# A change to a kernel

A Trainium2 kernel in raw Bass. Each change is traced through the code before it is run; then its result is given, and at the end why.

## The inputs

From the reference program:

~~~python
kernel_name = 'mk_adaln_attn_ffn_d1_seqx_r4_9fc849'
~~~

The reference program's inputs, by name, type and shape:

~~~text
x: float32 [8, 512, 256]
itok_B_0_7: int32 [8]
L0_cond_weight: float32 [8, 256, 256]
L0_cond_bias: float32 [8, 256]
L0_attn_W_Q: float32 [256, 256]
L0_attn_W_K: float32 [256, 256]
L0_attn_W_V: float32 [256, 256]
L0_attn_W_o: float32 [256, 256]
L0_cond2_wi: float32 [1024, 256]
L0_cond2_wo: float32 [256, 1024]
L0_cond2_common_wi_a: float32 [16, 256]
L0_cond2_common_wi_b: float32 [1024, 16]
L0_cond2_common_wo_a: float32 [16, 1024]
L0_cond2_common_wo_b: float32 [256, 16]
L0_cond2_experts_wi_a: float32 [8, 16, 256]
L0_cond2_experts_wi_b: float32 [8, 1024, 16]
L0_cond2_experts_wo_a: float32 [8, 16, 1024]
L0_cond2_experts_wo_b: float32 [8, 256, 16]
L0_ffn_w1: float32 [8, 256, 512]
L0_ffn_b1: float32 [8, 512]
L0_ffn_w2: float32 [8, 512, 512]
L0_ffn_b2: float32 [8, 512]
L0_ffn_w3: float32 [8, 512, 256]
L0_ffn_b3: float32 [8, 256]
L0_ffn_gate_w: float32 [256, 8]
L0_ffn_gate_b: float32 [8]
~~~

## The kernel

This version passes the check below. Parts that the changes do not touch are left out, as marked.

~~~python
from contextlib import ExitStack
import concourse.bass as bass
from concourse import mybir
F32 = mybir.dt.float32
F32R = mybir.dt.float32r
BF16 = mybir.dt.bfloat16
I32 = mybir.dt.int32
U32 = mybir.dt.uint32
ALU = mybir.AluOpType
ACT = mybir.ActivationFunctionType
AX = mybir.AxisListType
P = 128
B, S, D = 8, 512, 256
KD = D // P
TB = S // P
HEADS, DH = 16, 16
STRIP = 64
HC = HEADS * STRIP // P
PART = 32
# ... lines 20 to 23 left out
NE = 8
H = 512
KH = H // P
NT = B * TB
ROW = D + NE
AHEAD = 4
HIT_GROUP = NT // 4
TILES = (2 * B * S + NE * (P - 1)) // P
TW = TILES + TILES % 2
ROUTE_REST = 3240
BIG = 1.0e30
W1_AT, W2_AT, W3_AT = 0, KD * H, KD * H + KH * H
# ... lines 36 to 42 stand in the diff
UNITS = TB * HEADS
PAIR = 2
T_LAG, PV_LAG = 1, 2
INV_LAG, RT_LAG, NORM_LAG = 1, 2, 3
STEPS = UNITS // PAIR + NORM_LAG
def units_at(step):
    def units(n):
        return range(PAIR * n, PAIR * n + PAIR) if 0 <= PAIR * n < UNITS else ()
# ... lines 51 to 58 stand in the diff
           [(None, 0)] + [(("x1", t2), 0) for t2 in range(TB // 2)] +
           [(("h", t), piece) for t in range(TB) for piece in range(H_PIECES)] +
           [(("next", o), k) for o in range(KD) for k in range(KD)] +
           [(("ht", k), 0) for k in range(KD)] + [(("gate", 0), 0), (("softmax", 0), 0)])
# ... lines 63 to 67 left out
def opening(attends, feeds):
# ... lines 69 to 80 left out
def psum_plan(attends, feeds, leads):
# ... lines 82 to 95 left out
    for step in range(STEPS):
        ss, ts, pvs, _, rt, _ = units_at(step) if attends else ((), (), (), None, None, None)
# ... lines 98 to 106 left out
        for pv in pvs:
# ... lines 108 to 111 left out
class Round:
    first_plan, first_uses = psum_plan(True, False, True)
    full_plan, full_uses = psum_plan(True, True, True)
    end_plan, end_uses = psum_plan(True, True, False)
    last_plan, last_uses = psum_plan(False, True, False)
    def __init__(self, b):
        first, end, last = (isinstance(b, int) and b == i for i in (0, B - 1, B))
        self.n = b
        self.b = None if last else b
        self.p = None if first else b - 1
        self.leads = not end and not last
        self.plan = (Round.first_plan if first else Round.end_plan if end else Round.last_plan if last
                     else Round.full_plan)
        self.opening = opening(not last, not first)
    def filler(self, step):
        return filler_at(step, self.p is not None, self.leads)
    def start(self, i, more=0):
        if isinstance(self.n, int) and self.n == 0:
            return more
        if isinstance(self.n, int) and self.n == B:
            return Round.total(i) - Round.last_uses[i] + more
        return self.n * Round.full_uses[i] + (Round.first_uses[i] - Round.full_uses[i] + more)
    @staticmethod
    def total(i):
        return Round.first_uses[i] + (B - 2) * Round.full_uses[i] + Round.end_uses[i] + Round.last_uses[i]
def build_kernel(nc, xT, x_cond_w, x_cond_b, itok, wq, wk, wv, wo, wi_t, wo_t, lora_c, lora_e,
# ... lines 138 to 144 left out
    with outer:
        def sb(name, shape, dt, ctx=outer):
            return ctx.enter_context(nc.sbuf_tensor(name, shape, dt))
        def sem(name):
            return outer.enter_context(nc.semaphore(name))
        bank = [outer.enter_context(nc.psum_tensor(f"bank{i}", [P, 512], F32)) for i in range(8)]
# ... lines 151 to 177 stand in the diff
        wq_raw = sb("wq_raw", [P, KD, D], F32, part_a)
        wk_sb = sb("wk_sb", [P, KD, D], F32, part_a)
        wv_sb = sb("wv_sb", [P, KD, D], F32, part_a)
        wo_sb = sb("wo_sb", [P, KD, D], F32, part_a)
        sel_sb = sb("sel_sb", [P, 4, 4, P], F32R, part_a)
        nmax = sb("nmax", [P, 8], F32, part_a)
        rsum = sb("rsum", [P, 2, HEADS], F32, part_a)
# ... lines 185 to 197 left out
        with ExitStack() as shared:
            parts = sb("parts", [P, KD, 4, S], F32R, shared)
        hid_high = sb("hid_high", [P, KF, S], F32R, part_a)
# ... lines 201 to 206 stand in the diff
            x1t = sb("x1t", [P, KD, S], F32, shared)
        ht_sb = sb("ht_sb", [P, KD, S], F32, part_a)
        gw_sb = sb("gw_sb", [P, KD, NE], F32, part_a)
        glog = sb("glog", [P, TB, NE], F32, part_a)
        gmax = sb("gmax", [P, TB], F32, part_a)
        gexp = sb("gexp", [P, TB, NE], F32, part_a)
        gsum = sb("gsum", [P, TB], F32, part_a)
        ginv = sb("ginv", [P, TB], F32, part_a)
# ... lines 215 to 221 stand in the diff
        run_e = sb("run_e", [1, NE], I32)
        run_end = sb("run_end", [1, NE], I32)
        gather_id = sb("gather_id", [P, TILES], U32)
        scatter_id = sb("scatter_id", [P, TILES], U32)
        with ExitStack() as route:
# ... lines 227 to 229 left out
            rk = sb("rk", [P, NT, NE], F32, route)
            lg2 = sb("lg2", [P, NT, NE], F32, route)
            hot = [sb(f"hot{c}", [P, NT, NE], F32, route) for c in range(2)]
            hots = sb("hots", [P, NT, NE], BF16, route)
# ... lines 234 to 239 stand in the diff
            s_j = sb("s_j", [P, 2, NT], F32, route)
            s_i = sb("s_i", [P, 2, NT], I32, route)
            hit_r = sb("hit_r", [P, 2, HIT_GROUP, P], F32R, route)
            hit_j = sb("hit_j", [P, 2, HIT_GROUP, TW], F32, route)
            hit_v = sb("hit_v", [P, 2, HIT_GROUP, TW], F32R, route)
            ids_f = sb("ids_f", [P, TILES], F32, route)
# ... lines 246 to 261 stand in the diff
        gid = sb("gid", [P, 1], U32)
        sid = sb("sid", [P, 1], U32)
        wsel = sb("wsel", [P, TILES], F32)
# ... lines 265 to 275 left out
        b1_sb = sb("b1_sb", [P, NE, H], F32)
        b2_sb = sb("b2_sb", [P, NE, H], F32)
        b3_sb = sb("b3_sb", [P, NE, D], F32)
        full = [sem(f"bank{i}_filled") for i in range(8)]
        free = [sem(f"bank{i}_drained") for i in range(8)]
# ... lines 281 to 301 left out
        s_vzero = sem("s_vzero")
# ... lines 303 to 306 left out
        s_rchain = sem("s_rchain")
        s_rconst = sem("s_rconst")
# ... lines 309 to 314 left out
        s_route = sem("s_route")
        s_wpiece = sem("s_wpiece")
        s_whigh = sem("s_whigh")
# ... lines 318 to 323 stand in the diff
        s_xg = sem("s_xg")
        s_wsel = sem("s_wsel")
        s_xh = sem("s_xh")
# ... lines 327 to 337 left out
        BX, BT1, BT2, BL1, BL2, BL3 = 0, 1, 2, 3, 4, 5
        block = outer.enter_context(nc.Block())
        def filled(eng, name, rd):
            i, k = rd.plan[name]
            eng.wait_ge(full[i], rd.start(i, k + 1))
        def drained(eng, name, rd):
            i, k = rd.plan[name]
            eng.wait_ge(free[i], rd.start(i, k + 2))
        def vacant(eng, name, rd, after=()):
            least = {rd.plan[name][0]: rd.plan[name][1] + 1}
            for other in after:
                i, k = rd.plan[other]
                least[i] = max(least.get(i, 0), k + 2)
            for i, v in least.items():
                eng.wait_ge(free[i], rd.start(i, v))
        def at(name, rd):
            return bank[rd.plan[name][0]]
        def done(ins, name, rd):
            ins.then_inc(full[rd.plan[name][0]], 1)
        def taken(ins, name, rd):
            ins.then_inc(free[rd.plan[name][0]], 1)
# ... lines 359 to 369 left out
        def _(sp):
# ... lines 371 to 401 left out
            def turn(rd, last=False):
# ... lines 403 to 419 left out
                if rd.b is not None and not last:
                    if rd.p is None:
                        wait_for(rd, full, conds[-1:], [v_read])
                        wait_for(rd, free, conds, v_cond)
                    else:
                        for i, v_full, v_free in v_led:
                            sp.wait_ge(full[i], v_full)
                            sp.sem_inc(s_tick, 1)
                            sp.wait_ge(free[i], v_free)
                            sp.sem_inc(s_tick, 1)
                    load_in(b1_, e_next)
                if rd.p is not None:
                    if rd.b is not None:
                        wait_for(rd, free, x1ts, v_x1t)
                        load_res(rd.b)
                        wait_for(rd, full, folds, v_fold)
                        load_lora(e)
                    wait_for(rd, free, x1s, v_x1)
# ... lines 438 to 448 left out
            sp.dma_start(mask_f[:, :], maskd).then_inc(s_const, 16)
            sp.dma_start(sel_f[:, :, :, :], sel).then_inc(s_sel_f, 16)
            sp.dma_start(wo_sb[:, :, :], wo).then_inc(s_mid, 16)
# ... lines 452 to 457 left out
            sp.dma_start(gw_sb[:, :, :], gate_w).then_inc(s_mid, 16)
            sp.dma_start(gb_sb[:, :], gate_b.partition_broadcast(P)).then_inc(s_mid, 16)
            turn(Round(0))
# ... lines 461 to 480 stand in the diff
            sp.wait_ge(s_wsplit, 32 * NE * W_PIECES)
# ... lines 482 to 487 stand in the diff
                    sp.wait_ge(full[BL3], v_out)
                    sp.sem_inc(s_tick, 1)
                if r >= 1:
                    sp.wait_ge(s_w, 16 * r)
                sp.dma_start(wst[:, (r + 1) % W_SLOTS, :, :].bitcast(F32),
                             wsplit[bass.ds(e_run, 1), :, :, :].rearrange("o p h n -> (o p) h n")).then_inc(s_w, 16)
            sp.wait_ge(s_w, 16 * NE)
            sp.wait_ge(s_add, 16 * TILES)
        @block.tensor
        def _(pe):
            for i in range(8):
                pe.sem_inc(free[i], 1)
            def mm(*a, **k):
                return nc.tensor.matmul(*a, **k)
            def product(rd, n, piece=None):
# ... lines 503 to 518 left out
                elif what in ("q", "k"):
                    if n == ("q", 0) and p is not None:
                        for i in LEAD_BANKS:
                            pe.wait_ge(free[i], rd.start(i, 1))
# ... lines 523 to 554 left out
                elif what == "x1t":
                    if m == 0:
                        pe.wait_ge(free[PV_BANK], rd.start(PV_BANK, 1))
# ... lines 558 to 606 left out
            def turn(rd):
# ... lines 608 to 617 left out
                for step in range(STEPS):
# ... lines 619 to 623 left out
                    ss, ts, pvs, _, rt, _ = units_at(step)
# ... lines 625 to 644 left out
                    if rt is not None:
                        n = ("rt", rt)
                        pe.wait_ge(s_rrep, b * TB + (rt + 1))
                        vacant(pe, n, rd)
                        for k in range(KD):
                            ins = nc.tensor.transpose(at(n, rd)[:, k * P:(k + 1) * P],
                                                      rrep[:, k * P:(k + 1) * P], id_f[:, :])
# ... lines 652 to 671 stand in the diff
            with pe.Fori(1, B - 1) as b:
                turn(Round(b))
            turn(Round(B - 1))
            turn(Round(B))
            pe.wait_ge(s_ohot, 1)
            pe.wait_ge(s_rconst, 16 * N_RC)
            pe.wait_ge(free[PRE_BANK], before_b[PRE_BANK] + 1)
# ... lines 679 to 685 left out
            ins.then_inc(full[PRE_BANK], 1)
            pe.wait_ge(free[ID_BANK], before_b[ID_BANK] + 1)
            for n in range(2 * NT // HIT_GROUP):
                pe.wait_ge(s_hit_r, n + 1)
                pe.wait_ge(s_hit_v, n + 1)
                for t in range(HIT_GROUP):
                    ins = mm(bank[ID_BANK][:, 0:TW], hit_r[:, n % 2, t, :], hit_v[:, n % 2, t, :],
# ... lines 693 to 705 stand in the diff
                pe.wait_ge(s_xg, 16 * j + 16)
                pe.wait_ge(free[BX], up(BX, j))
                for k in range(KD):
                    ins = nc.tensor.transpose(bank[BX][:, k * P:(k + 1) * P], xg[:, k * P:(k + 1) * P], id_f[:, :])
                ins.then_inc(full[BX], 1)
            def g_trans(j, g, s_g, bt):
                pe.wait_ge(s_g, j + 1)
                pe.wait_ge(free[bt], up(bt, j))
                for k in range(KH):
                    ins = nc.tensor.transpose(bank[bt][:, k * P:(k + 1) * P], g[:, k * P:(k + 1) * P], id_f[:, :])
                ins.then_inc(full[bt], 1)
            def dense(dst, high, low, where, first, width, ks):
                for k in range(ks):
                    cols = slice(first + k * width, first + (k + 1) * width)
                    w_h, w_l = (wst[:, bass.ds(where, 1), part, cols].rearrange("p o n -> p (o n)") for part in (0, 1))
                    mm(dst, high[:, k, :], w_h, start=(k == 0), stop=False)
# ... lines 722 to 732 stand in the diff
                dense(bank[BL2][:, :], g1t_high, g1t_low, where, W2_AT, H, KH).then_inc(full[BL2], 1)
            def layer3(j, where):
                pe.wait_ge(free[BT2], up(BT2, j) + 1)
# ... lines 736 to 766 stand in the diff
                if what == "cond" or what == "next" and piece == KD - 1:
                    if m == 0:
                        act.wait_ge(s_in, b * 48 + (48 if what == "cond" else 96))
                    filled(act, n, rd)
                    ins = nc.scalar.activation(cond[:, m, :], at(n, rd)[:, :], ACT.Identity, bias=bc_sb[:, m:m + 1])
                elif what in ("q", "k"):
                    filled(act, n, rd)
                    nc.scalar.copy(parts[:, m, 0 if what == "q" else 2, :], at(n, rd)[:, :]).then_inc(s_hi, 1)
# ... lines 775 to 783 stand in the diff
                elif what == "x1t":
                    drained(act, n, rd)
                    nc.scalar.copy(x_high[:, m, :], x1t[:, m, :]).then_inc(s_x_high, 1)
                    return
                elif what in ("fold_i", "fold_o"):
# ... lines 789 to 793 left out
                    nc.scalar.copy(dst, at(n, rd)[:, :]).then_inc(s_eff_high, 1)
                    return
                elif what == "hid" and piece in (None, KD - 1):
                    filled(act, n, rd)
                    nc.scalar.activation(hid_high[:, m, :], at(n, rd)[:, :], ACT.Relu).then_inc(s_hid_high, 1)
# ... lines 799 to 814 left out
            def turn(rd):
                b, p = rd.b, rd.p
                for n in rd.opening:
                    if p is None and n == ("q", 0):
                        act.wait_ge(s_const, 16 * N_CONST)
                        nc.scalar.copy(id_b[:, :], id_f[:, :])
                        nc.scalar.copy(mask_b[:, :], mask_f[:, :]).then_inc(s_idb, 1)
                        act.wait_ge(s_vzero, 1)
                    if p is None and n == ("qs", 0):
# ... lines 824 to 829 stand in the diff
                        if n_fill is not None:
                            take(rd, n_fill, piece)
                        continue
                    ss, ts, _, _, rt, _ = units_at(step)
                    for s in ss:
                        i, h = divmod(s, HEADS)
                        n = ("s", s)
                        act.wait_ge(s_max, b * UNITS + (s + 1))
# ... lines 838 to 854 stand in the diff
                        if rt > 0:
                            drained(act, ("pv", rt - 1), rd)
                        taken(nc.scalar.copy(rt_sb[:, :], at(n, rd)[:, 0:D]), n, rd)
# ... lines 858 to 869 left out
            def high(j, i, dst, n, s_high):
                act.wait_ge(full[i], fl(i, j))
                nc.scalar.copy(dst[:, :, :].rearrange("p k t -> p (k t)"), bank[i][:, 0:n]).then_inc(s_high, 1)
            def step(p, has):
# ... lines 874 to 892 left out
        def _(dve):
            V = nc.vector
            dve.wait_ge(s_const, 16 * N_CONST)
            V.tensor_scalar(wq_raw[:, :, :].rearrange("p k n -> p (k n)"), wq_raw[:, :, :].rearrange("p k n -> p (k n)"),
                            DH ** -0.5, None, ALU.mult).then_inc(s_prep, 1)
# ... lines 898 to 914 left out
            def take(rd, n, piece=None):
                what, m = n
                b, p = rd.b, rd.p
                if what in ("q", "k"):
# ... lines 919 to 921 left out
                    ins = V.scalar_tensor_tensor(parts[:, m, slot + 1, :], parts[:, m, slot, :].bitcast(F32), -1.0,
# ... lines 923 to 935 left out
                elif what == "x1t":
# ... lines 937 to 939 left out
                    ins = V.tensor_tensor(x1t[:, m, :], at(n, rd)[:, :], x_res[:, m, :], ALU.add)
                elif what == "hid" and piece in (None, KD - 1):
                    dve.wait_ge(s_hid_high, p * KF + (m + 1))
                    ins = V.scalar_tensor_tensor(hid_low[:, m, :], at(n, rd)[:, :], 0.0,
# ... lines 944 to 952 left out
                elif what == "gate":
# ... lines 954 to 956 left out
                    drained(dve, n, rd)
                    V.tensor_copy(logits[:, bass.ds(p * TB, TB), :], glog[:, :, :])
                    V.tensor_reduce(gmax[:, :], glog[:, :, :], AX.X, ALU.max).then_inc(s_gchain, 1)
# ... lines 960 to 963 left out
                elif what == "softmax":
                    dve.wait_ge(s_gexp, p + 1)
                    V.tensor_reduce(gsum[:, :], gexp[:, :, :], AX.X, ALU.add).then_inc(s_gchain, 1)
# ... lines 967 to 969 left out
                    V.tensor_tensor(h_sb[:, :, D:ROW], gexp[:, :, :], ginv[:, :].unsqueeze(2).to_broadcast([P, TB, NE]),
                                    ALU.mult).then_inc(s_hdone, 1)
# ... lines 972 to 975 left out
            def turn(rd):
# ... lines 977 to 982 left out
                for step in range(STEPS):
# ... lines 984 to 994 left out
                    if norm is not None:
                        n = ("pv", norm)
                        drained(dve, ("rt", norm), rd)
                        filled(dve, n, rd)
                        taken(V.tensor_tensor(ot_sb[:, :, norm * P:(norm + 1) * P],
                                              at(n, rd)[:, 0:D].rearrange("p (k t) -> p k t", k=KD),
                                              rt_sb[:, :].rearrange("p (k t) -> p k t", k=KD), ALU.mult), n, rd)
                    for t in ts:
                        if not on_act(t):
# ... lines 1004 to 1010 stand in the diff
                        drained(dve, ("s", inv * HEADS + HEADS - 1), rd)
                        V.reciprocal(rinv[:, :], rsum[:, inv % 2, :]).then_inc(s_chain, 1)
                        dve.wait_ge(s_chain, b * TB + (inv + 1))
                        V.tensor_copy(rrep[:, :].rearrange("p (h d) -> p h d", d=DH),
                                      rinv[:, :].unsqueeze(2).to_broadcast([P, HEADS, DH])).then_inc(s_rrep, 1)
# ... lines 1016 to 1024 left out
            def link(ins):
                links[0] += 1
                ins.then_inc(s_rchain, 1)
                dve.wait_ge(s_rchain, links[0])
            def over_e(ap):
                return ap.unsqueeze(2).to_broadcast([P, NT, NE])
            for i in range(8):
                dve.wait_ge(full[i], before_b[i])
                dve.wait_ge(free[i], before_b[i] + 1)
            dve.wait_ge(s_rconst, 16 * N_RC)
            link(V.memset(ones_b[:, :], 1.0))
# ... lines 1036 to 1042 stand in the diff
                link(V.tensor_tensor(rk[:, :, :], src[:, :, :], over_e(m1[:, :]), ALU.is_equal))
                link(V.tensor_tensor(rk[:, :, :], rk[:, :, :],
                                     thr_sb[:, 2 * NT:2 * NT + NE].unsqueeze(1).to_broadcast([P, NT, NE]), ALU.mult))
                link(V.tensor_reduce(m1[:, :], rk[:, :, :], AX.X, ALU.max))
# ... lines 1047 to 1050 left out
                                                logits[:, :, :].rearrange("p t e -> p (t e)"), ALU.mult, ALU.add))
            V.tensor_tensor(hots[:, :, :], hot[0][:, :, :], hot[1][:, :, :], ALU.add).then_inc(s_ohot, 1)
            dve.wait_ge(full[PRE_BANK], before_b[PRE_BANK] + 1)
            link(V.tensor_tensor(cmpt[:, :, :],
# ... lines 1055 to 1062 stand in the diff
            dve.wait_ge(free[PRE_BANK], before_b[PRE_BANK] + 2)
            for c in range(2):
                link(V.tensor_tensor(rk[:, :, :], hot[c][:, :, :], pre[:, :, :], ALU.mult))
                link(V.tensor_reduce(slot[:, :], rk[:, :, :], AX.X, ALU.add))
                link(V.tensor_copy(s_i[:, 0, :], slot[:, :]))
# ... lines 1068 to 1073 stand in the diff
                    dve.wait_ge(s_hitu, n - 1)
                V.tensor_tensor(hit_r[:, n % 2, :, :], iota_r_sb[:, :].unsqueeze(1).to_broadcast([P, HIT_GROUP, P]),
                                s_r[:, c, t0:t0 + HIT_GROUP].unsqueeze(2).to_broadcast([P, HIT_GROUP, P]),
                                ALU.is_equal).then_inc(s_hit_r, 1)
                if n >= 2:
                    dve.wait_ge(s_hit_v, n - 1)
# ... lines 1080 to 1117 stand in the diff
            for d in range(AHEAD):
                link(V.tensor_copy(etab[:, 0:TILES - d, d], expert_f[:, d:TILES]))
            dve.wait_ge(s_hitu, 2 * NT // HIT_GROUP)
            V.tensor_copy(ids_g[:, :], bank[ID_BANK][:, 0:TILES]).then_inc(free[ID_BANK], 1)
            dve.wait_ge(free[ID_BANK], before_b[ID_BANK] + 2)
# ... lines 1123 to 1135 left out
            def up(i, j):
                return before_c[i] + 1 + j
            def fl(i, j):
                return before_b[i] + (1 if i == PRE_BANK else 0) + 1 + j
            def low(j, i, dst, top, n, s_high):
                dve.wait_ge(s_high, j + 1)
                V.tensor_tensor(dst[:, :, :].rearrange("p k t -> p (k t)"), bank[i][:, 0:n],
                                top[:, :, :].rearrange("p k t -> p (k t)").bitcast(F32), ALU.subtract
                                ).then_inc(free[i], 1)
            def x_low_part(j, e):
                dve.wait_ge(s_xg, 16 * j + 16)
                V.tensor_copy(wsel[:, bass.ds(j, 1)], xg[:, bass.ds(e + D, 1)]).then_inc(s_wsel, 1)
                low(j, BX, xgt_low, xgt_high, D, s_xh)
            def add_bias(j, e, bl, z, bias, s_z):
                dve.wait_ge(full[bl], fl(bl, j))
                V.tensor_tensor(z[:, :], bank[bl][:, :], bias[:, bass.ds(e, 1), :].rearrange("p o n -> p (o n)"),
                                ALU.add).then_inc(s_z, 1)
            def step(p, has):
# ... lines 1154 to 1160 left out
                if has(p - 2):
                    dve.wait_ge(full[BL3], fl(BL3, p - 2))
                    V.tensor_tensor(y0[:, :], bank[BL3][:, 0:D], b3_sb[:, bass.ds(e[0], 1), :].rearrange("p o n -> p (o n)"),
                                    ALU.add).then_inc(free[BL3], 1)
                if has(p):
                    low(p, BT1, g1t_low, g1t_high, H, s_g1h)
                if has(p - 2):
                    dve.wait_ge(free[BL3], up(BL3, p - 2) + 1)
                    if not (isinstance(p, int) and p == 2):
                        dve.wait_ge(s_add, 16 * (p - 2))
                    V.tensor_scalar(y_sb[:, :], y0[:, :], wsel[:, bass.ds(p - 2, 1)], None, ALU.mult).then_inc(s_y, 1)
# ... lines 1172 to 1178 left out
            with dve.Fori(3, TILES - 1) as p:
                step(p, lambda j: True)
            for p in range(TILES - 1, TILES + 2):
# ... lines 1182 to 1188 stand in the diff
                if piece or not isinstance(b, int) or b:
                    pool.wait_ge(s_wsplit, n * 32)
                    pool.sem_inc(s_tick, 1)
                pool.dma_start(w_rest[:, :], w_all[bass.ds(b, 1), :, cols].rearrange("o p n -> (o p) n")
                               ).then_inc(s_wpiece, 16)
                pool.wait_ge(s_whigh, n + 1)
# ... lines 1195 to 1206 left out
            pool.wait_ge(s_rconst, 16 * N_RC)
            for n in range(2 * NT // HIT_GROUP):
# ... lines 1209 to 1212 left out
                nc.gpsimd.tensor_tensor(hit_v[:, n % 2, :, :], hit_j[:, n % 2, :, :],
                                        tok_sb[:, t0:t0 + HIT_GROUP].unsqueeze(2).to_broadcast([P, HIT_GROUP, TW]),
                                        ALU.mult).then_inc(s_hit_v, 1)
            pool.wait_ge(s_route, 1)
            pool.wait_ge(s_hout, 16 * B + 1)
            pool.wait_ge(s_x1out, 16 * B + 1)
            def gather(j, vj1):
                nc.gpsimd.tensor_copy(gid[:, :], gather_id[:, bass.ds(j, 1)]).then_inc(s_gid, 1)
                pool.wait_ge(s_gid, vj1)
                pool.sem_inc(s_tick, 1)
                nc.gpsimd.indirect_dma_start(
                    xg[:, :], None, hrows, bass.IndirectOffsetOnAxis(ap=gid[:, 0:1], axis=0),
                    bounds_check=B * S - 1, oob_is_err=False).then_inc(s_xg, 16)
            def scatter(j, vj1):
                nc.gpsimd.tensor_copy(sid[:, :], scatter_id[:, bass.ds(j, 1)]).then_inc(s_sid, 1)
# ... lines 1228 to 1230 left out
                nc.gpsimd.indirect_dma_start(
                    out_rows, bass.IndirectOffsetOnAxis(ap=sid[:, 0:1], axis=0), y_sb[:, :], None,
                    bounds_check=B * S - 1, oob_is_err=False, compute_op=ALU.add).then_inc(s_add, 16)
            def xg_free(v_bank, v_sel):
                pool.wait_ge(full[BX], v_bank)
# ... lines 1236 to 1256 left out
def kernel(**inputs):
# ... lines 1258 to 1261 left out
    def chunked(w):
        n, k, m = w.shape
        return w.reshape(n, k // P, P, m).transpose(0, 2, 1, 3)
    def get(name):
        return _np.asarray(inputs[name])
# ... lines 1267 to 1269 left out
    data = {
        "xT": chunked(get("x").transpose(0, 2, 1)),
        "cond_w": chunked(get("L0_cond_weight").transpose(0, 2, 1)),
        "cond_b": get("L0_cond_bias").reshape(NE, KD, P).transpose(0, 2, 1),
        "itok": get("itok_B_0_7").reshape(1, B),
# ... lines 1275 to 1281 stand in the diff
        "lora_e": lora_rows(*(get("L0_cond2_experts_" + n) for n in ("wi_a", "wi_b", "wo_a", "wo_b"))),
        "gate_w": chunked(get("L0_ffn_gate_w")[None])[0],
        "gate_b": get("L0_ffn_gate_b").reshape(NE),
# ... lines 1285 to 1295 left out
        "iota_r": _np.tile(iota, (P, 1)),
        "iota_t": _np.tile(_np.arange(TW, dtype=_np.float32), (P, 1)),
        "tok": (_np.arange(NT)[None, :] * P + _np.arange(P)[:, None] + 1).astype(_np.float32),
        "thr": _np.tile(_np.concatenate([_np.arange(2 * NT) * P, NE - _np.arange(NE), _np.tri(NE).reshape(-1),
# ... lines 1300 to 1313 left out
~~~

## The check

Each version is built for the chip and then run in the instruction-level simulator with its race detector on. The run must end, and the outputs must be finite and agree with the reference within bounds. A version can fail by a data race, a semaphore race, a deadlock, NaN or inf, wrong values, a read of memory that it has not written, or a refusal by the build. The simulator fills memory that was never written with NaN and refuses most reads of bytes that still belong to an earlier tile.

## Change 1, to the kernel above

~~~diff
--- before.py
+++ after.py
@@ -36,7 +36,8 @@
 W_ALL = W3_AT + KH * D
 W_PIECE = 512
 W_PIECES = W_ALL // W_PIECE
-W_STEP = 4
+W_OPENING = (0, 10)
+W_STEPS = (2, 8, 14, 19, 23, 28)
 W_SLOTS = 3
 RUN_AT = 2 * NT + NE
 PV_BANK = 6
@@ -51,8 +52,14 @@
     def tile(n):
         per = HEADS // PAIR
         return n // per if 0 <= n < UNITS // PAIR and n % per == per - 1 else None
-    return (units(step), units(step - T_LAG), units(step - PV_LAG),
+    def quad(n):
+        return range(PAIR * (n - 1), PAIR * (n + 1)) if n % 2 and 0 < PAIR * n < UNITS else ()
+    return (units(step), units(step - T_LAG), quad(step - PV_LAG),
             tile(step - INV_LAG), tile(step - RT_LAG), tile(step - NORM_LAG))
+PT_SLOTS = 6
+def place_of(h):
+    k, a, c = h // 8, h // 4 % 2, h % 4
+    return 8 * k + 2 * c + a
 HID_EARLY = 4
 H_PIECES = 4
 FILLERS = ([(("hid", j), k) for j in range(HID_EARLY, KF) for k in range(KD)] +
@@ -151,27 +158,22 @@
         id_f = sb("id_f", [P, P], F32)
         id_b = sb("id_b", [P, P], BF16)
         mask_b = sb("mask_b", [P, P], BF16)
-        mask_f = sb("mask_f", [P, P], F32)
         itok_sb = sb("itok_sb", [1, B], I32)
         gb_sb = sb("gb_sb", [P, NE], F32)
         logits = sb("logits", [P, NT, NE], F32)
-        tri_f = sb("tri_f", [P, P], F32)
-        iota_r_sb = sb("iota_r_sb", [P, P], F32)
-        iota_t_sb = sb("iota_t_sb", [P, TW], F32)
-        tok_sb = sb("tok_sb", [P, NT], F32)
-        thr_sb = sb("thr_sb", [P, RUN_AT + NE * NE + NE + 1], F32)
         attn = ExitStack()
         with attn:
             q_sb = sb("q_sb", [P, HC, S], F32R, attn)
             k_sb = sb("k_sb", [P, HC, S], F32R, attn)
-            v_sb = sb("v_sb", [P, TB, HEADS // 2, 2, 2, DH], F32, attn)
+            v_sb = sb("v_sb", [P, TB, HEADS, 2, DH], F32, attn)
             probs = sb("probs", [P, 4, S], F32, attn)
-            probs_t = sb("probs_t", [P, 4, S], F32, attn)
+            probs_t = sb("probs_t", [P, PT_SLOTS, S], F32, attn)
             x_in = sb("x_in", [P, KD, S], F32, attn)
             cond = sb("cond", [P, KD, S], F32, attn)
         with ExitStack() as weights:
             wst = sb("wst", [P, W_SLOTS, 2, W_ALL], F32R, weights)
         attn_space = sb("attn_space", [P, 2, 2, W_ALL], F32)
+        behind_attn = sb("behind_attn", [P, PT_SLOTS - 4, S], F32)
         x_res = sb("x_res", [P, KD, S], F32, part_a)
         wc_sb = sb("wc_sb", [P, KD, D], F32, part_a)
         bc_sb = sb("bc_sb", [P, KD], F32, part_a)
@@ -201,6 +203,8 @@
         with ExitStack() as shared:
             sel_f = sb("sel_f", [P, 4, 4, P], F32, shared)
         hid_low = sb("hid_low", [P, KF, S], F32R, part_a)
+        with ExitStack() as shared:
+            mask_f = sb("mask_f", [P, P], F32, shared)
         x1_sb = sb("x1_sb", [P, TB, D], F32, part_a)
         h_sb = sb("h_sb", [P, TB, ROW], F32, part_a)
         with ExitStack() as shared:
@@ -215,7 +219,12 @@
         w_rest = sb("w_rest", [P, W_PIECE], F32, part_a)
         w_high = sb("w_high", [P, W_PIECE], F32R, part_a)
         part_a.close()
-        weight_space = sb("weight_space", [P, 2, W_ALL], F32)
+        weight_space = sb("weight_space", [P, 2 * W_ALL - (PT_SLOTS - 4) * S], F32)
+        tri_f = sb("tri_f", [P, P], F32)
+        iota_r_sb = sb("iota_r_sb", [P, P], F32)
+        iota_t_sb = sb("iota_t_sb", [P, TW], F32)
+        tok_sb = sb("tok_sb", [P, NT], F32)
+        thr_sb = sb("thr_sb", [P, RUN_AT + NE * NE + NE + 1], F32)
         etab = sb("etab", [1, TILES, AHEAD], I32)
         slots = sb("slots", [1, TILES, AHEAD], I32)
         nwait = sb("nwait", [1, TILES], I32)
@@ -234,6 +243,7 @@
             pre = sb("pre", [P, NT, NE], F32, route)
             cmpt = sb("cmpt", [P, NE, NT * 2], F32, route)
             ntile = sb("ntile", [P, NE], F32, route)
+            sums = sb("sums", [P, NE, NE], F32, route)
             tbase = sb("tbase", [P, NE + 1], F32, route)
             slot = sb("slot", [P, NT], F32, route)
             s_r = sb("s_r", [P, 2, NT], F32, route)
@@ -246,16 +256,18 @@
             ids_g = sb("ids_g", [P, TILES], F32, route)
             starts = sb("starts", [1, TILES, NE - 1], F32, route)
             expert_f = sb("expert_f", [1, TILES], F32, route)
-            tb9 = sb("tb9", [1, NE + 1], F32, route)
             used = sb("used", [1, NE], F32, route)
             nth = sb("nth", [1, NE], F32, route)
             sq = sb("sq", [1, NE, NE], F32, route)
             sq2 = sb("sq2", [1, NE, NE], F32, route)
             run_f = sb("run_f", [1, 2, NE], F32, route)
+            sq3 = sb("sq3", [1, NE, NE], F32, route)
+            sq4 = sb("sq4", [1, NE, NE], F32, route)
+            begun2 = sb("begun2", [1, TILES, NE], F32, route)
             begun = sb("begun", [1, TILES, NE], F32, route)
             nrun = sb("nrun", [1, TILES], F32, route)
             turns = sb("turns", [1, 2, TILES], F32, route)
-            place = sb("place", [1, TILES], F32, route)
+            place = sb("place", [1, 2, TILES], F32, route)
         xg = sb("xg", [P, ROW], F32)
         xgt_high = sb("xgt_high", [P, KD, P], F32R)
         xgt_low = sb("xgt_low", [P, KD, P], F32R)
@@ -318,6 +330,7 @@
         s_wlow = sem("s_wlow")
         s_wsplit = sem("s_wsplit")
         s_runs = sem("s_runs")
+        s_slots = sem("s_slots")
         s_w = sem("s_w")
         s_bias = sem("s_bias")
         s_gid = sem("s_gid")
@@ -461,20 +474,17 @@
             with sp.Fori(1, B - 1) as b:
                 turn(Round(b))
             turn(Round(B - 1), last=True)
-            sp.dma_start(tri_f[:, :], tri).then_inc(s_rconst, 16)
-            sp.dma_start(iota_r_sb[:, :], iota_r).then_inc(s_rconst, 16)
-            sp.dma_start(iota_t_sb[:, :], iota_t).then_inc(s_rconst, 16)
-            sp.dma_start(tok_sb[:, :], tok).then_inc(s_rconst, 16)
-            sp.dma_start(thr_sb[:, :], thr).then_inc(s_rconst, 16)
-            for i in range(8):
-                sp.wait_ge(full[i], Round(B).start(i))
-                sp.wait_ge(free[i], Round(B).start(i) + 1)
             turn(Round(B))
             sp.wait_ge(s_x1out, 16 * B + 1)
             sp.wait_ge(s_hout, 16 * B + 1)
             for i in range(8):
                 sp.wait_ge(full[i], before_b[i])
                 sp.wait_ge(free[i], before_b[i] + 1)
+            sp.dma_start(tri_f[:, :], tri).then_inc(s_rconst, 16)
+            sp.dma_start(iota_r_sb[:, :], iota_r).then_inc(s_rconst, 16)
+            sp.dma_start(iota_t_sb[:, :], iota_t).then_inc(s_rconst, 16)
+            sp.dma_start(tok_sb[:, :], tok).then_inc(s_rconst, 16)
+            sp.dma_start(thr_sb[:, :], thr).then_inc(s_rconst, 16)
             sp.dma_start(b1_sb[:, :, :].rearrange("p e d -> p (e d)"), b1.partition_broadcast(P)).then_inc(s_bias, 16)
             sp.dma_start(b2_sb[:, :, :].rearrange("p e d -> p (e d)"), b2.partition_broadcast(P)).then_inc(s_bias, 16)
             sp.dma_start(b3_sb[:, :, :].rearrange("p e d -> p (e d)"), b3.partition_broadcast(P)).then_inc(s_bias, 16)
@@ -482,6 +492,8 @@
             sp.wait_ge(s_runs, 1)
             for r in range(NE):
                 e_run = sp.value_load(run_e[0:1, r:r + 1], min_val=0, max_val=NE - 1)
+                if r == W_SLOTS:
+                    sp.wait_ge(s_runs, 2)
                 if r >= W_SLOTS:
                     v_end = sp.value_load(run_end[0:1, r - W_SLOTS:r - W_SLOTS + 1], min_val=0, max_val=TILES)
                     v_out = sp.snap(v_end + before_c[BL3])
@@ -652,20 +664,23 @@
                         done(ins, n, rd)
                     if n_fill is not None:
                         product(rd, n_fill, piece)
-                    for pv in pvs:
-                        i, h = divmod(pv, HEADS)
+                    if pvs:
+                        i, h0 = divmod(pvs[0], HEADS)
                         n = ("pv", i)
-                        if h == 0:
-                            vacant(pe, n, rd, [("t", pv)])
+                        if h0 == 0:
+                            vacant(pe, n, rd, [("t", pv) for pv in pvs])
                         else:
-                            drained(pe, ("t", pv), rd)
-                        r, col = PART * (h % 8 // 2), P * (h // 8)
+                            for pv in pvs[2:]:
+                                drained(pe, ("t", pv), rd)
+                        k, half = divmod(h0 // 4, 2)
                         for kb in range(i + 1):
-                            ins = mm(at(n, rd)[r:r + PART, col:col + P],
-                                     v_sb[:, kb, h // 2, h % 2, :, :].rearrange("p a d -> p (a d)"),
-                                     probs_t[:, pv % 4, kb * P:(kb + 1) * P],
-                                     start=(h % 2 == 0 and kb == 0), stop=(h % 2 == 1 and kb == i))
-                        if h == HEADS - 1:
+                            for pv in pvs:
+                                h, c = pv % HEADS, pv % 4
+                                ins = mm(at(n, rd)[PART * c:PART * (c + 1), k * P:(k + 1) * P],
+                                         v_sb[:, kb, h, :, :].rearrange("p a d -> p (a d)"),
+                                         probs_t[:, pv % PT_SLOTS, kb * P:(kb + 1) * P],
+                                         start=(half == 0 and kb == 0), stop=(half == 1 and kb == i))
+                        if h0 + 4 == HEADS:
                             done(ins, n, rd)
             turn(Round(0))
             pe.wait_ge(s_mid, 16 * N_MID)
@@ -693,13 +708,15 @@
                              start=(n == 0 and t == 0), stop=(n == 2 * NT // HIT_GROUP - 1 and t == HIT_GROUP - 1))
                 ins.then_inc(s_hitu, 1)
             pe.wait_ge(s_route, 1)
-            s_regs = [pe.alloc_register(f"pe_slot{d}") for d in range(3)]
-            def places(p):
-                j = p - 2
-                at_ = bass.ds(max(j, 0), 1) if isinstance(j, int) else bass.ds(j, 1)
-                pe.load(s_regs, slots[0:1, at_, 0:3].rearrange("p o d -> p (o d)"))
-                e = [pe.snap(reg, min_val=0, max_val=W_SLOTS - 1) for reg in s_regs]
-                return [None] * -j + e if isinstance(j, int) and j < 0 else e
+            pe.wait_ge(s_slots, 1)
+            s_regs = [pe.alloc_register(f"pe_slot{d}") for d in range(AHEAD)]
+            def places(j):
+                pe.load(s_regs, slots[0:1, bass.ds(j, 1), :].rearrange("p o d -> p (o d)"))
+                return [pe.snap(reg, min_val=0, max_val=W_SLOTS - 1) for reg in s_regs[:3]]
+            def place_of_tile(j):
+                return pe.value_load(slots[0:1, j, 0:1], min_val=0, max_val=W_SLOTS - 1)
+            def loads_until(j):
+                return pe.value_load(nwait[0:1, bass.ds(j, 1)], min_val=16, max_val=16 * NE)
             def up(i, j):
                 return before_c[i] + 1 + j
             def x_trans(j):
@@ -722,11 +739,10 @@
                     mm(dst, high[:, k, :], w_l, start=False, stop=False)
                     ins = mm(dst, low[:, k, :], w_h, start=False, stop=(k == ks - 1))
                 return ins
-            def layer1(p, where):
-                v_w = pe.value_load(nwait[0:1, bass.ds(p, 1)], min_val=16, max_val=16 * NE)
+            def layer1(j, where, v_w):
                 pe.wait_ge(s_w, v_w)
                 pe.sem_inc(s_tick, 1)
-                pe.wait_ge(free[BX], up(BX, p) + 1)
+                pe.wait_ge(free[BX], up(BX, j) + 1)
                 dense(bank[BL1][:, :], xgt_high, xgt_low, where, W1_AT, H, KD).then_inc(full[BL1], 1)
             def layer2(j, where):
                 pe.wait_ge(free[BT1], up(BT1, j) + 1)
@@ -736,31 +752,40 @@
                 pe.wait_ge(free[BL3], up(BL3, j))
                 dense(bank[BL3][:, 0:D], g2t_high, g2t_low, where, W3_AT, D, KH).then_inc(full[BL3], 1)
             def step(p, has):
-                where = places(p)
-                if has(p):
-                    layer1(p, where[2])
-                if has(p + 1):
-                    x_trans(p + 1)
-                if has(p - 1):
-                    layer2(p - 1, where[1])
+                if isinstance(p, int) and p < 2:
+                    at3, at2, at1 = None, place_of_tile(p), place_of_tile(p + 1)
+                else:
+                    at3, at2, at1 = places(p - 2)
+                v_w = loads_until(p + 1) if has(p + 1) else None
                 if has(p):
                     g_trans(p, g1, s_g1, BT1)
                 if has(p - 2):
-                    layer3(p - 2, where[0])
+                    layer3(p - 2, at3)
                 if has(p - 1):
                     g_trans(p - 1, g2, s_g2, BT2)
+                if has(p + 1):
+                    layer1(p + 1, at1, v_w)
+                if has(p + 2):
+                    x_trans(p + 2)
+                if has(p):
+                    layer2(p, at2)
             def some(j):
                 return 0 <= j < TILES
             x_trans(0)
+            layer1(0, place_of_tile(0), loads_until(0))
+            x_trans(1)
             for p in (0, 1):
                 step(p, some)
-            with pe.Fori(2, TILES - 1) as p:
+            with pe.Fori(2, TILES - 2) as p:
                 step(p, lambda j: True)
-            for p in range(TILES - 1, TILES + 2):
+            for p in range(TILES - 2, TILES + 2):
                 step(p, some)
         @block.scalar
         def _(act):
             act.sem_inc(s_x1out, 1)
+            def cast(b, n):
+                act.wait_ge(s_wpiece, b * (16 * W_PIECES) + 16 * (n + 1))
+                nc.scalar.copy(w_high[:, :], w_rest[:, :]).then_inc(s_whigh, 1)
             def take(rd, n, piece=None):
                 what, m = n
                 b, p = rd.b, rd.p
@@ -775,9 +800,10 @@
                     return
                 elif what == "v":
                     filled(act, n, rd)
-                    v_ps = at(n, rd)[:, :].rearrange("p (t s e d) -> p t s e d", t=2, e=2, d=DH)
-                    nc.scalar.copy(v_sb[:, 2 * m:2 * m + 2, :, 0, 0, :], v_ps[:, :, :, 0, :])
-                    ins = nc.scalar.copy(v_sb[:, 2 * m:2 * m + 2, :, 1, 1, :], v_ps[:, :, :, 1, :])
+                    v_ps = at(n, rd)[:, :].rearrange("p (q a c d) -> p q a c d", a=2, c=4, d=DH)
+                    v_to = v_sb[:, 2 * m:2 * m + 2, :, :, :].rearrange("p t (k a c) s d -> p (t k) a c s d", a=2, c=4)
+                    for half in range(2):
+                        ins = nc.scalar.copy(v_to[:, :, half, :, half, :], v_ps[:, :, half, :, :])
                 elif what == "qs":
                     filled(act, n, rd)
                     ins = nc.scalar.copy(q_sb[:, m, :], at(n, rd)[:, :])
@@ -824,6 +850,8 @@
                         act.wait_ge(s_sel_f, 16)
                         nc.scalar.copy(sel_sb[:, :, :, :], sel_f[:, :, :, :]).then_inc(s_sel, 1)
                     take(rd, n)
+                    if b is not None and rd.opening.index(n) in W_OPENING:
+                        cast(b, W_OPENING.index(rd.opening.index(n)))
                 for step in range(STEPS):
                     n_fill, piece = rd.filler(step)
                     if b is None:
@@ -838,17 +866,16 @@
                         if h == 0 and i >= 2:
                             act.wait_ge(s_rrep, b * TB + (i - 1))
                         taken(nc.scalar.activation(probs[:, s % 4, 0:(i + 1) * P], at(n, rd)[:, 0:(i + 1) * P], ACT.Exp,
-                                                   bias=nmax[:, s % 8:s % 8 + 1], accum_out=rsum[:, i % 2, h:h + 1]),
+                                                   bias=nmax[:, s % 8:s % 8 + 1], accum_out=rsum[:, i % 2, place_of(h):place_of(h) + 1]),
                               n, rd)
                     for t in ts:
                         if on_act(t):
                             n = ("t", t)
                             w = (t // HEADS + 1) * P
                             filled(act, n, rd)
-                            taken(nc.scalar.copy(probs_t[:, t % 4, 0:w], at(n, rd)[:, 0:w]), n, rd)
-                    if step % W_STEP == W_STEP - 1 and step // W_STEP < W_PIECES:
-                        act.wait_ge(s_wpiece, b * (16 * W_PIECES) + 16 * (step // W_STEP + 1))
-                        nc.scalar.copy(w_high[:, :], w_rest[:, :]).then_inc(s_whigh, 1)
+                            taken(nc.scalar.copy(probs_t[:, t % PT_SLOTS, 0:w], at(n, rd)[:, 0:w]), n, rd)
+                    if step in W_STEPS:
+                        cast(b, len(W_OPENING) + W_STEPS.index(step))
                     if rt is not None:
                         n = ("rt", rt)
                         filled(act, n, rd)
@@ -1004,7 +1031,7 @@
                             n = ("t", t)
                             w = (t // HEADS + 1) * P
                             filled(dve, n, rd)
-                            taken(V.tensor_copy(probs_t[:, t % 4, 0:w], at(n, rd)[:, 0:w]), n, rd)
+                            taken(V.tensor_copy(probs_t[:, t % PT_SLOTS, 0:w], at(n, rd)[:, 0:w]), n, rd)
                     if n_fill is not None:
                         take(rd, n_fill, piece)
                     if inv is not None:
@@ -1036,7 +1063,7 @@
             link(V.tensor_copy(tri_sb[:, :], tri_f[:, :]))
             link(V.memset(etab[:, :, :], 0))
             link(V.memset(slots[:, :, :], 0))
-            link(V.memset(tbase[:, :], 0.0))
+            link(V.memset(tbase[:, 0:1], 0.0))
             for c in range(2):
                 src = logits if c == 0 else lg2
                 link(V.tensor_reduce(m1[:, :], src[:, :, :], AX.X, ALU.max))
@@ -1055,8 +1082,10 @@
                                  bank[PRE_BANK][:, NT * NE:(NT + 1) * NE].unsqueeze(2).to_broadcast([P, NE, 2 * NT]),
                                  thr_sb[:, 0:2 * NT].unsqueeze(1).to_broadcast([P, NE, 2 * NT]), ALU.is_gt))
             link(V.tensor_reduce(ntile[:, :], cmpt[:, :, :], AX.X, ALU.add))
-            for e in range(NE):
-                link(V.tensor_tensor(tbase[:, e + 1:e + 2], tbase[:, e:e + 1], ntile[:, e:e + 1], ALU.add))
+            lower = thr_sb[:, RUN_AT:RUN_AT + NE * NE].rearrange("p (r e) -> p r e", e=NE)
+            index = thr_sb[0:1, RUN_AT + NE * NE:RUN_AT + NE * NE + NE + 1]
+            link(V.tensor_tensor(sums[:, :, :], ntile[:, :].unsqueeze(1).to_broadcast([P, NE, NE]), lower, ALU.mult))
+            link(V.tensor_reduce(tbase[:, 1:NE + 1], sums[:, :, :], AX.X, ALU.add))
             V.scalar_tensor_tensor(pre[:, :, :], tbase[:, 0:NE].unsqueeze(1).to_broadcast([P, NT, NE]), float(P),
                                    bank[PRE_BANK][:, 0:NT * NE].rearrange("p (t e) -> p t e", e=NE),
                                    ALU.mult, ALU.add).then_inc(free[PRE_BANK], 1)
@@ -1068,6 +1097,21 @@
                 link(V.tensor_scalar(s_i[:, 1, :], s_i[:, 0, :], 7, None, ALU.arith_shift_right))
                 link(V.tensor_copy(s_j[:, c, :], s_i[:, 1, :]))
                 link(V.scalar_tensor_tensor(s_r[:, c, :], s_j[:, c, :], -float(P), slot[:, :], ALU.mult, ALU.add))
+            def by_tile(ap):
+                return ap.unsqueeze(1).to_broadcast([1, TILES, NE])
+            def by_row(ap):
+                return ap.unsqueeze(1).to_broadcast([1, NE, NE])
+            def by_col(ap):
+                return ap.unsqueeze(2).to_broadcast([1, NE, NE])
+            link(V.memset(tbase[0:1, NE:NE + 1], float(TILES)))
+            link(V.tensor_tensor(used[:, :], tbase[0:1, 1:NE + 1], tbase[0:1, 0:NE], ALU.is_gt))
+            link(V.tensor_tensor(sq[:, :, :], by_row(used[:, :]), lower[0:1, :, :], ALU.mult))
+            link(V.tensor_reduce(nth[:, :], sq[:, :, :], AX.X, ALU.add))
+            link(V.tensor_tensor(sq2[:, :, :], by_row(nth[:, :]), by_col(index[:, 1:NE + 1]), ALU.is_equal))
+            link(V.tensor_tensor(sq3[:, :, :], sq2[:, :, :], by_row(used[:, :]), ALU.mult))
+            link(V.tensor_tensor(sq4[:, :, :], sq3[:, :, :], by_row(index[:, 0:NE]), ALU.mult))
+            link(V.tensor_reduce(run_f[:, 0, :], sq4[:, :, :], AX.X, ALU.add))
+            V.tensor_copy(run_e[:, :], run_f[:, 0, :]).then_inc(s_runs, 1)
             for n in range(2 * NT // HIT_GROUP):
                 c, t0 = divmod(n * HIT_GROUP, NT)
                 if n >= 2:
@@ -1080,38 +1124,20 @@
                 V.tensor_tensor(hit_j[:, n % 2, :, :], iota_t_sb[:, :].unsqueeze(1).to_broadcast([P, HIT_GROUP, TW]),
                                 s_j[:, c, t0:t0 + HIT_GROUP].unsqueeze(2).to_broadcast([P, HIT_GROUP, TW]),
                                 ALU.is_equal).then_inc(s_hit_j, 1)
-            def by_tile(ap):
-                return ap.unsqueeze(1).to_broadcast([1, TILES, NE])
-            def by_row(ap):
-                return ap.unsqueeze(1).to_broadcast([1, NE, NE])
-            def by_col(ap):
-                return ap.unsqueeze(2).to_broadcast([1, NE, NE])
-            lower = thr_sb[0:1, RUN_AT:RUN_AT + NE * NE].rearrange("p (r e) -> p r e", e=NE)
-            index = thr_sb[0:1, RUN_AT + NE * NE:RUN_AT + NE * NE + NE + 1]
-            link(V.memset(tb9[:, NE:NE + 1], float(TILES)))
-            link(V.tensor_copy(tb9[:, 0:NE], tbase[0:1, 0:NE]))
-            link(V.tensor_tensor(used[:, :], tb9[:, 1:NE + 1], tb9[:, 0:NE], ALU.is_gt))
-            link(V.tensor_tensor(sq[:, :, :], by_row(used[:, :]), lower, ALU.mult))
-            link(V.tensor_reduce(nth[:, :], sq[:, :, :], AX.X, ALU.add))
-            link(V.tensor_tensor(sq[:, :, :], by_row(nth[:, :]), by_col(index[:, 1:NE + 1]), ALU.is_equal))
-            link(V.tensor_tensor(sq[:, :, :], sq[:, :, :], by_row(used[:, :]), ALU.mult))
-            link(V.tensor_tensor(sq2[:, :, :], sq[:, :, :], by_row(index[:, 0:NE]), ALU.mult))
-            link(V.tensor_reduce(run_f[:, 0, :], sq2[:, :, :], AX.X, ALU.add))
-            link(V.tensor_tensor(sq2[:, :, :], sq[:, :, :], by_row(tb9[:, 1:NE + 1]), ALU.mult))
-            link(V.tensor_reduce(run_f[:, 1, :], sq2[:, :, :], AX.X, ALU.add))
-            link(V.tensor_copy(run_end[:, :], run_f[:, 1, :]))
-            V.tensor_copy(run_e[:, :], run_f[:, 0, :]).then_inc(s_runs, 1)
+            link(V.tensor_tensor(sq[:, :, :], sq3[:, :, :], by_row(tbase[0:1, 1:NE + 1]), ALU.mult))
+            link(V.tensor_reduce(run_f[:, 1, :], sq[:, :, :], AX.X, ALU.add))
+            V.tensor_copy(run_end[:, :], run_f[:, 1, :]).then_inc(s_runs, 1)
             link(V.tensor_tensor(begun[:, :, :], iota_t_sb[0:1, 0:TILES].unsqueeze(2).to_broadcast([1, TILES, NE]),
-                                 by_tile(tb9[:, 0:NE]), ALU.is_ge))
-            link(V.tensor_tensor(begun[:, :, :], begun[:, :, :], by_tile(used[:, :]), ALU.mult))
-            link(V.tensor_reduce(nrun[:, :], begun[:, :, :], AX.X, ALU.add))
-            link(V.tensor_scalar(turns[:, 0, :], nrun[:, :], 3.0, -3.0, ALU.is_ge, ALU.mult))
+                                 by_tile(tbase[0:1, 0:NE]), ALU.is_ge))
+            link(V.tensor_tensor(begun2[:, :, :], begun[:, :, :], by_tile(used[:, :]), ALU.mult))
+            link(V.tensor_reduce(nrun[:, :], begun2[:, :, :], AX.X, ALU.add))
+            V.tensor_scalar(turns[:, 0, :], nrun[:, :], 3.0, -3.0, ALU.is_ge, ALU.mult)
             link(V.tensor_scalar(turns[:, 1, :], nrun[:, :], 6.0, -3.0, ALU.is_ge, ALU.mult))
-            link(V.tensor_tensor(place[:, :], nrun[:, :], turns[:, 0, :], ALU.add))
-            link(V.tensor_tensor(place[:, :], place[:, :], turns[:, 1, :], ALU.add))
-            for d in range(3):
-                link(V.tensor_copy(slots[:, 0:TILES - d, d], place[:, d:TILES]))
-            link(V.tensor_scalar(nwait[:, :], nrun[:, :], 16.0, None, ALU.mult))
+            link(V.tensor_tensor(place[:, 0, :], nrun[:, :], turns[:, 0, :], ALU.add))
+            link(V.tensor_tensor(place[:, 1, :], place[:, 0, :], turns[:, 1, :], ALU.add))
+            for d, ahead in enumerate((0, 2, 3)):
+                V.tensor_copy(slots[:, 0:TILES - ahead, d], place[:, 1, ahead:TILES])
+            V.tensor_scalar(nwait[:, :], nrun[:, :], 16.0, None, ALU.mult).then_inc(s_slots, 1)
             link(V.tensor_tensor(starts[:, :, :], iota_t_sb[0:1, 0:TILES].unsqueeze(2).to_broadcast([1, TILES, NE - 1]),
                                  tbase[0:1, 1:NE].unsqueeze(1).to_broadcast([1, TILES, NE - 1]), ALU.is_ge))
             link(V.tensor_reduce(expert_f[:, :], starts[:, :, :], AX.X, ALU.add))
@@ -1182,7 +1208,7 @@
                 step(p, some)
         @block.gpsimd
         def _(pool):
-            nc.gpsimd.memset(v_sb[:, :, :, :, :, :].rearrange("p t s e a d -> p (t s e a d)"), 0.0).then_inc(s_vzero, 1)
+            nc.gpsimd.memset(v_sb[:, :, :, :, :].rearrange("p t h a d -> p (t h a d)"), 0.0).then_inc(s_vzero, 1)
             def split(b, piece):
                 n = b * W_PIECES + piece
                 cols = slice(piece * W_PIECE, (piece + 1) * W_PIECE)
@@ -1275,7 +1301,7 @@
         "wq": chunked(get("L0_attn_W_Q")[None])[0],
         "wk": chunked(get("L0_attn_W_K")[None])[0],
         "wv": chunked(get("L0_attn_W_V")[None])[0],
-        "wo": chunked(get("L0_attn_W_o")[None])[0],
+        "wo": chunked(get("L0_attn_W_o").reshape(KD, 2, 4, DH, D).transpose(0, 2, 1, 3, 4).reshape(1, D, D))[0],
         "wi_t": chunked(get("L0_cond2_wi").T[None])[0],
         "wo_t": chunked(get("L0_cond2_wo").T[None])[0],
         "lora_c": lora_rows(*(get("L0_cond2_common_" + n) for n in ("wi_a", "wi_b", "wo_a", "wo_b"))),
~~~

### Trace

1. Hunks in order.
 - Constants: `W_STEP` becomes `W_OPENING`, `W_STEPS`; `quad`, `PT_SLOTS = 6`, `place_of` arrive.
 - SBUF: `mask_f` goes over `x1_sb`; five constants move behind `weight_space`; `v_sb` is reshaped; `probs_t` gets 6 slots; `behind_attn` arrives; `weight_space` shrinks.
 - Route: `sums`, `sq3`, `sq4`, `begun2` are added, `place` doubles, `tb9` goes.
 - SP: constant DMAs move after `turn(Round(B))`; 16 waits go; `s_runs` is awaited at 2 for r = 3.
 - PE: PV by quads; the expert loop is rotated; `s_slots` arrives.
 - ACT: `v` copies, `cast`, `rsum` column, `probs_t` slot. DVE: slot, prefix sums, run table moved, fewer links. Pool: memset shape. Host: `wo` permuted.

2. Aliasing of `wst`. W_ALL = 1024 + 2048 + 1024 = 4096, so `wst` is 3*2*4096*4 = 98304 B. The attention group is 16384 + 16384 + 8192 + 8192 + 12288 + 4096 + 4096 = 69632 B. `attn_space` 65536 plus `behind_attn` 4096 is also 69632. `weight_space` is (8192 - 1024)*4 = 28672, and 69632 + 28672 = 98304. The constants start exactly past `wst`.

3. Do the constants land on live part_a bytes? SP now waits `full[i] >= before_b[i]`, `free[i] >= before_b[i] + 1`, `s_x1out` and `s_hout` before the five DMAs. Readers wait `s_rconst` at `16 * N_RC`. The removed waits stood behind the five DMAs in their old early position, in front of `turn(Round(B))`. The `w_rest` buffers close part_a, far past offset 28672, so the pending splits are not touched by these constants.

4. `mask_f` lies under `x1_sb`. It is loaded at the start and read in round 0 at ("q", 0); `x1_sb` belongs to feeding rounds, p not None, from round 1. Attention results that depend on `mask_b` stand between them.

5. PV quads. Step 3: n = 1, units 0..3, slots 0..3, while t = 4, 5 fill slots 4, 5. Step 4: t = 6, 7 go to slots 0, 1; their `filled` needs PE transposes issued after the step 3 PV, and the Trainium skill, on TensorE, says matmuls complete in program order. Step 5: units 4..7 read slots 4, 5, 0, 1 while t = 8, 9 take 2, 3. The last quad is n = 31 at step 33, units 60..63. Tile 0 ends at step 9, and norm is at step 10.

6. For h0 > 0 only `pvs[2:]` are awaited. Are units pvs[0], pvs[1] drained? They were transposed one step before pvs[2], pvs[3]. Either reuse of the T banks or the same copying engine would cover them; `on_act` and the plan are left out, so this stays undecided.

7. PV arithmetic. Head h = 8k + 4a + c writes partitions 32c..32c+31, column block k; `v_sb[..., h, a, :]` holds V and the other half is the zero from the memset. Row = 32c + 16a + d. `place_of` gives 8k + 2c + a, times 16 the same row. `wo` transposed to (k, c, a, d) matches.
 Start flags: h0 = 0 and 8 start, each in its own quadrant c. The start for k = 1 clears bits of a block whose k = 0 group has ended; the Trainium skill, on PSUM, says data stays. Groups interleaved over c are in different quadrants.

8. `v` copies: `v_ps` is [P, 4, 2, 4, 16]; `v_to` merges t (stride 512) and k (stride 256, count 2), which is legal. Both sides are [P, 4, 4, 16].

9. Casts: 2 + 6 = 8 = W_PIECES, and all steps are below 35. Each waits `16 * (n + 1)`; Pool issues piece n after `s_wsplit` reaches 32n. Position 10 must exist in `opening`; that list is left out, but cond, q, k, v plus 8 qs and 8 ks names pass eleven.

10. Expert loop. Old order after the prologue: l1(p), xt(p+1), l2(p-1), gt(p), l3(p-2), gt2(p-1). New: gt(p), l3(p-2), gt2(p-1), l1(p+1), xt(p+2), l2(p). This is the same sequence rotated, with xt(0), l1(0), xt(1) in front; the tail p = 69..72 ends at l3(70). `slots` columns hold j, j+2, j+3; with j = p-2 these are p-2, p, p+1, matching `at3, at2, at1`. PE loads four columns; column 3 is the memset zero.

11. Unlinked DVE writes: `turns[:, 0, :]` is followed by a linked op on the same FIFO engine before `place` reads it. The three `slots` copies precede `nwait`, which raises `s_slots`. `run_e` is complete at `s_runs` 1, `run_end` at 2, read after the r = 3 wait. Prefix sum: `lower` row r sums e <= r into `tbase[r+1]`, as before. `tbase[0:1, NE]` becomes TILES after `pre` is awaited through `free[PRE_BANK]`; later reads stop at the intended column.

12. The growth of the route group needs a question: what bounds it? `b1_sb` is loaded by SP right after the constants, with no wait on routing, so the route group must end before `b1_sb`. What separates them is `xg` and the buffers after it, plus whatever `ROUTE_REST = 3240` pads. That constant is unchanged.
 Growth: `sums` 256, `sq3` 256, `sq4` 256, `begun2` 71*8*4 = 2272, `place` +284, `tb9` -36: 3288 B.

13. Sum of the route group. Old printed: rk 1024, lg2 1024, hot 2048, hots 512, pre 1024, cmpt 2048, ntile 32, tbase 36, slot 128, s_r/s_j/s_i 768, hit_r 8192, hit_j and hit_v 9216, ids 568, starts 1988, expert_f 284, tb9/used/nth 100, sq/sq2 512, run_f 64, begun 2272, nrun 284, turns 568, place 284 = 32976. `m1`, `ones_b`, `tri_sb` add about 640: 33616. New: about 36904.

14. Sum in front of `b1_sb`. xg 1056, xgt pair 2048, gid/sid/wsel 292 = 3396. Printed uses name z and g for two layers (4 * 2048), the g1t and g2t pairs (4 * 2048), y0 and y_sb (2048): 21828. With 3240 F32 words, 12960, this is 34788. The old group fits by about 1.2 KiB; the new one runs over by about 2.1 KiB. Declarations 265 to 275 are left out, so this rests on sizes of printed uses; eleven lines match ten buffers and one pad.

15. Consequence: the tail, `begun`, `nrun`, `turns`, `place`, lies on partition 0 of `b1_sb`. SP's `b1` DMA has no semaphore against DVE's writes of these, and DVE does not wait on `s_bias` there. That is an unordered DMA write against engine accesses.

16. Weighing: attention, the wo order, the expert rotation, the run tables and the `wst` alias hold up. The quad's missing two drains are possible but probably covered. The strongest suspicion is the route growth of 3288 B against an unchanged pad, which would be met first as a race between the `b1_sb` load and the run table. The hidden declarations leave real room for a pass.

Verdict before the run: it fails with a data race (chance of passing: 47 in 100).

### Result

The version failed with a data race.

~~~text
RaceCondition: Single-core race (core 0)
WRITE(begun) without proper synchronization with prior op WRITE(b1_sb) that updates s_bias to 16, but this WRITE only waited on s_bias >= 0. The prior op is SDMA packets on HWDGE queue of SP (qSPDynamicHW) engines 0,1,2,3,4,5,6,7,8,9,10,11,12,13,14,15 (#83 on engine 0).
Prior Instruction I-308 :  SP DMACopy out=[dt.float32@b1_sb_set:[[4096, 128], [1, 4096]]] in=[dt.float32@in_b1_set:[[0, 128], [1, 4096]]] queue=qSPDynamicHW mode=Copy oob_is_err=True cce_op=AluOpType.bypass single_packet=False ant_dge_precooked=True  update:S[s_bias]+=16
Current Instruction I-7776 : DVE TensorTensor out=[dt.float32@begun_set:[[568, 1], [1, 568]]] in=[dt.float32@iota_t_sb_set:[[72, 1], [1, 71], [0, 8]], dt.float32@tbase_set:[[9, 1], [0, 71], [1, 8]]] op=AluOpType.is_ge  update:S[s_rchain]++1
~~~

## Trying a fix

Steps 12 to 15 found it: WRITE(begun), I-7776, meets the b1_sb DMA, I-308, having waited only on s_bias >= 0. The 3288 B growth pushed the route tail over b1_sb. The repair must return the group to its old size; a larger pad could push the biases onto live w_rest.

~~~diff
--- before.py
+++ after.py
@@ -244,5 +244,4 @@
             cmpt = sb("cmpt", [P, NE, NT * 2], F32, route)
             ntile = sb("ntile", [P, NE], F32, route)
-            sums = sb("sums", [P, NE, NE], F32, route)
             tbase = sb("tbase", [P, NE + 1], F32, route)
             slot = sb("slot", [P, NT], F32, route)
@@ -262,11 +261,8 @@
             sq2 = sb("sq2", [1, NE, NE], F32, route)
             run_f = sb("run_f", [1, 2, NE], F32, route)
-            sq3 = sb("sq3", [1, NE, NE], F32, route)
-            sq4 = sb("sq4", [1, NE, NE], F32, route)
-            begun2 = sb("begun2", [1, TILES, NE], F32, route)
             begun = sb("begun", [1, TILES, NE], F32, route)
             nrun = sb("nrun", [1, TILES], F32, route)
             turns = sb("turns", [1, 2, TILES], F32, route)
-            place = sb("place", [1, 2, TILES], F32, route)
+            place = sb("place", [1, TILES], F32, route)
         xg = sb("xg", [P, ROW], F32)
         xgt_high = sb("xgt_high", [P, KD, P], F32R)
@@ -1085,6 +1081,6 @@
             lower = thr_sb[:, RUN_AT:RUN_AT + NE * NE].rearrange("p (r e) -> p r e", e=NE)
             index = thr_sb[0:1, RUN_AT + NE * NE:RUN_AT + NE * NE + NE + 1]
-            link(V.tensor_tensor(sums[:, :, :], ntile[:, :].unsqueeze(1).to_broadcast([P, NE, NE]), lower, ALU.mult))
-            link(V.tensor_reduce(tbase[:, 1:NE + 1], sums[:, :, :], AX.X, ALU.add))
+            link(V.tensor_tensor(cmpt[:, :, 0:NE], ntile[:, :].unsqueeze(1).to_broadcast([P, NE, NE]), lower, ALU.mult))
+            link(V.tensor_reduce(tbase[:, 1:NE + 1], cmpt[:, :, 0:NE], AX.X, ALU.add))
             V.scalar_tensor_tensor(pre[:, :, :], tbase[:, 0:NE].unsqueeze(1).to_broadcast([P, NT, NE]), float(P),
                                    bank[PRE_BANK][:, 0:NT * NE].rearrange("p (t e) -> p t e", e=NE),
@@ -1109,7 +1105,7 @@
             link(V.tensor_reduce(nth[:, :], sq[:, :, :], AX.X, ALU.add))
             link(V.tensor_tensor(sq2[:, :, :], by_row(nth[:, :]), by_col(index[:, 1:NE + 1]), ALU.is_equal))
-            link(V.tensor_tensor(sq3[:, :, :], sq2[:, :, :], by_row(used[:, :]), ALU.mult))
-            link(V.tensor_tensor(sq4[:, :, :], sq3[:, :, :], by_row(index[:, 0:NE]), ALU.mult))
-            link(V.tensor_reduce(run_f[:, 0, :], sq4[:, :, :], AX.X, ALU.add))
+            link(V.tensor_tensor(sq2[:, :, :], sq2[:, :, :], by_row(used[:, :]), ALU.mult))
+            link(V.tensor_tensor(sq[:, :, :], sq2[:, :, :], by_row(index[:, 0:NE]), ALU.mult))
+            link(V.tensor_reduce(run_f[:, 0, :], sq[:, :, :], AX.X, ALU.add))
             V.tensor_copy(run_e[:, :], run_f[:, 0, :]).then_inc(s_runs, 1)
             for n in range(2 * NT // HIT_GROUP):
@@ -1125,17 +1121,17 @@
                                 s_j[:, c, t0:t0 + HIT_GROUP].unsqueeze(2).to_broadcast([P, HIT_GROUP, TW]),
                                 ALU.is_equal).then_inc(s_hit_j, 1)
-            link(V.tensor_tensor(sq[:, :, :], sq3[:, :, :], by_row(tbase[0:1, 1:NE + 1]), ALU.mult))
+            link(V.tensor_tensor(sq[:, :, :], sq2[:, :, :], by_row(tbase[0:1, 1:NE + 1]), ALU.mult))
             link(V.tensor_reduce(run_f[:, 1, :], sq[:, :, :], AX.X, ALU.add))
             V.tensor_copy(run_end[:, :], run_f[:, 1, :]).then_inc(s_runs, 1)
             link(V.tensor_tensor(begun[:, :, :], iota_t_sb[0:1, 0:TILES].unsqueeze(2).to_broadcast([1, TILES, NE]),
                                  by_tile(tbase[0:1, 0:NE]), ALU.is_ge))
-            link(V.tensor_tensor(begun2[:, :, :], begun[:, :, :], by_tile(used[:, :]), ALU.mult))
-            link(V.tensor_reduce(nrun[:, :], begun2[:, :, :], AX.X, ALU.add))
+            link(V.tensor_tensor(begun[:, :, :], begun[:, :, :], by_tile(used[:, :]), ALU.mult))
+            link(V.tensor_reduce(nrun[:, :], begun[:, :, :], AX.X, ALU.add))
             V.tensor_scalar(turns[:, 0, :], nrun[:, :], 3.0, -3.0, ALU.is_ge, ALU.mult)
             link(V.tensor_scalar(turns[:, 1, :], nrun[:, :], 6.0, -3.0, ALU.is_ge, ALU.mult))
-            link(V.tensor_tensor(place[:, 0, :], nrun[:, :], turns[:, 0, :], ALU.add))
-            link(V.tensor_tensor(place[:, 1, :], place[:, 0, :], turns[:, 1, :], ALU.add))
+            link(V.tensor_tensor(place[:, :], nrun[:, :], turns[:, 0, :], ALU.add))
+            link(V.tensor_tensor(place[:, :], place[:, :], turns[:, 1, :], ALU.add))
             for d, ahead in enumerate((0, 2, 3)):
-                V.tensor_copy(slots[:, 0:TILES - ahead, d], place[:, 1, ahead:TILES])
+                V.tensor_copy(slots[:, 0:TILES - ahead, d], place[:, ahead:TILES])
             V.tensor_scalar(nwait[:, :], nrun[:, :], 16.0, None, ALU.mult).then_inc(s_slots, 1)
             link(V.tensor_tensor(starts[:, :, :], iota_t_sb[0:1, 0:TILES].unsqueeze(2).to_broadcast([1, TILES, NE - 1]),
~~~

The route group becomes 36 B smaller than in the passing kernel, while the buffers between it and b1_sb are unchanged, so the overlap should close without a new space total. Each reused buffer is rewritten only after a linked last read, and the number of links stays the same. The remaining risk is a second fault behind this one, in the expert loop or the unlinked writes; attention already ran before the stop. Chance of passing: 82 in 100.

The patched version passed the check.

The run confirms that a smaller route group ends the race; it was not run on a chip. The patch cures the fault and gives up the separate scratch buffers, none tested alone. "The repair must return the group to its old size" is false: the group only has to end before `b1_sb`, or the `b1` load has to be ordered against the scratch accesses to the shared bytes. That a larger pad could push the biases onto "live w_rest" rests on left-out declarations.

## Why change 1 failed

The rule comes from the message and the code: two unordered writes to the same bytes race. Before the change about 1172 B of slack, on the inferred layout, protected these lines. On a chip (not run) the load could overwrite the run table, or the table expert 0's bias and, by this layout, the first bytes of expert 1's, in partition 0. The skill's DMA page gives the completion semaphore as the only ordering for a landed DMA.

The trace in hindsight. Steps 12 to 15 decided it. Recounted, 32976, 33616, 36904, 21828 and 34788 all hold, as do 98304 B in step 2 and the unit numbers in step 5.

Steps 12 and 14 rested on left-out declarations, including the pad's unit; the message, which names both buffers, bears out the overlap but not each size. Step 9 guessed the length of `opening`, and step 6 left the drains of the first two units of a quad open. The patched version passed with both unchanged, which settles them for the simulator only.

To carry over. When a change adds scratch buffers to a group whose space is reused by later buffers loaded early, add up the group in bytes against the hand-set pad, and look for a wait between the early load and the last scratch writes.
